# A change to a kernel

A Trainium2 kernel in Tile for eight cores. Each change is traced through the code before it is run; then its result is given, and at the end why.

## The inputs

From the reference program:

~~~python
kernel_name = 'mk_conv_seq_d1_conv_nchw1024_735131'
_drawn_inputs = setup_float32
def setup_float32(seed: int = 0):
    np.random.seed(seed)
    _w = jnp.asarray
    def _rec_inputs():
        import jax
        import jax.numpy as jnp
        _gk = jax.random.key(0)
        x = -0.0003929 + 0.9999 * jax.random.normal(jax.random.fold_in(_gk, 1), (16, 1024, 32, 32), jnp.float32)
        return x
    x = _rec_inputs()
    def _L0_conv_setup():
        import jax, jax.numpy as jnp
        import numpy as np
        import math
        B, CIN, CP, H, W = (16, 1024, 512, 32, 32)
        ORDER = 2
        GAMMA = 0.0001
        EPS = 1e-05
        def _rbf_kernel(t, p, g):
            b, c, h, w = t.shape
            n = c * h * w
            tf = t.reshape(b, n)
            pf = p.reshape(b, n)
            gf = g.reshape(b, n)
            beta = math.exp(-2.0 * GAMMA)
            alphas = [math.sqrt((2.0 * GAMMA) ** o / math.factorial(o) * beta) for o in range(ORDER + 1)]
            t_taylor = jnp.stack([jnp.float32(a) * tf ** o for o, a in enumerate(alphas)], axis=1)
            p_taylor = jnp.stack([jnp.float32(a) * pf ** o for o, a in enumerate(alphas)], axis=1)
            att = jnp.einsum('bkn,bn->bk', p_taylor, gf)
            out = jnp.einsum('bk,bkn->bn', att, t_taylor)
            return out.reshape(b, c, h, w)
        key = jax.random.key(0)
        k = jax.random.split(key, 5)
        x = jax.random.normal(k[0], (B, CIN, H, W), dtype=jnp.float32)
        s_in = 1.0 / math.sqrt(CIN)
        s_p = 1.0 / math.sqrt(CP)
        Wt = jax.random.normal(k[1], (CP, CIN), dtype=jnp.float32) * s_in
        Wp = jax.random.normal(k[2], (CP, CIN), dtype=jnp.float32) * s_in
        Wg = jax.random.normal(k[3], (CP, CIN), dtype=jnp.float32) * s_in
        Wz = jax.random.normal(k[4], (CIN, CP), dtype=jnp.float32) * s_p
        gn_w = jnp.ones((CIN,), dtype=jnp.float32)
        gn_b = jnp.zeros((CIN,), dtype=jnp.float32)
        return {'x': x, 'Wt': Wt, 'Wp': Wp, 'Wg': Wg, 'Wz': Wz, 'gn_w': gn_w, 'gn_b': gn_b}
    _L0_conv_all = _L0_conv_setup()
    _L0_conv_in = {k: v for k, v in _L0_conv_all.items() if k in ('Wt', 'Wp', 'Wg', 'Wz', 'gn_w', 'gn_b', )}
    del _L0_conv_all
    return {
        "x": x,
        "L0_conv_Wt": _L0_conv_in["Wt"],
        "L0_conv_Wp": _L0_conv_in["Wp"],
        "L0_conv_Wg": _L0_conv_in["Wg"],
        "L0_conv_Wz": _L0_conv_in["Wz"],
        "L0_conv_gn_w": _L0_conv_in["gn_w"],
        "L0_conv_gn_b": _L0_conv_in["gn_b"],
    }
def setup_float32(seed=0):
    import zlib
    import numpy as np
    out = dict(_drawn_inputs(seed))
    spreads = {'L0_conv_gn_w': (1.0, 0.2), 'L0_conv_gn_b': (0.0, 0.1)}
    factors = {'L0_conv_Wt': 8.0, 'L0_conv_Wp': 8.0}
    for name, (base, spread) in spreads.items():
        noise = np.random.default_rng([zlib.crc32(name.encode()), seed]).standard_normal(out[name].shape)
        drawn = base * np.exp(spread * noise) if base else spread * noise
        out[name] = jnp.asarray(drawn.astype(out[name].dtype))
    for name, factor in factors.items():
        out[name] = (out[name] * factor).astype(out[name].dtype)
    return out
def setup_inputs():
    return {k: jnp.asarray(v).astype(jnp.bfloat16) for k, v in setup_float32(0).items()}
~~~

## The kernel

This version passes the check below.

~~~python
import math
import numpy as np
import concourse.bass as bass
from concourse import mybir
from concourse.libnrt import PhysicalAddress, get_dma_mask_from_physical
from concourse.masks import make_identity
from concourse.replica_groups import logical_to_physical_core_id
BF = mybir.dt.bfloat16
F32 = mybir.dt.float32
ALU = mybir.AluOpType
ACTF = mybir.ActivationFunctionType
ET = mybir.EngineType
GAMMA = 0.0001
EPS = 1e-05
BETA = math.exp(-2.0 * GAMMA)
ALPHA2 = [((2.0 * GAMMA) ** o) / math.factorial(o) * BETA for o in range(3)]
NW = 8
PX = 256
KC = 8
IB = 4
JB = 8
NSLOT = 3
TOTAL = 1024.0 * 1024.0
CLASSES = [(1,), (2, 4), (6, 5), (3,), (7,)]
NCLS = len(CLASSES)
FIRST = [(n, i) for n in "pgt" for i in range(IB)]
ORDER = [(n, i) for h in (0, 2) for n in "pg" for i in (h, h + 1)] + [("t", i) for i in range(IB)]
def input_shard_spec():
    chip = ("core_a", "core_b", "hbm")
    return {
        "x": ("core_a", None, ("core_b", "hbm"), None),
        "L0_conv_Wg": (None, chip),
        "L0_conv_Wt": (None, chip),
        "L0_conv_Wz": (chip, None),
    }
def _route(arm):
    rank = arm.logical % 8
    parity = arm.pa.node_id & 1
    dst = logical_to_physical_core_id(arm.logical - rank, parity, trn_type="TRN2")
    mask = get_dma_mask_from_physical(arm.pa.phys, dst)
    return rank, PhysicalAddress.from_phys(dst), mask
def kernel(tc, ins, outs):
    nc = tc.nc
    x, out = ins["x"], outs[0]
    xv = x.rearrange("b (k p) h w -> b p k (h w)", p=128)
    ov = out.rearrange("b (j p) h w -> b p j (h w)", p=128)
    wp, wg, wt, wz = (ins["L0_conv_W" + c] for c in "pgtz")
    groups = [list(range(8))]
    tab = np.zeros((8, 8, 128), np.float32)
    for a in range(8):
        tab[a, (a // 4) * 4:(a // 4) * 4 + 4] = 1.0
    masks = nc.inline_tensor(tab, name="quad_masks")
    att_scale = np.array([[ALPHA2[0], ALPHA2[1], ALPHA2[2]] * 3], np.float32)
    z_scale = np.array([[128.0 / TOTAL, 128.0 / TOTAL, 1.0 / TOTAL]], np.float32)
    scales = nc.inline_tensor(np.concatenate([att_scale, z_scale], axis=1), name="stat_scales")
    from contextlib import ExitStack
    with ExitStack() as es:
        const = es.enter_context(tc.sbuf_pool(name="const", bufs=1))
        nat = es.enter_context(tc.sbuf_pool(name="nat", bufs=1))
        work = es.enter_context(tc.sbuf_pool(name="work", bufs=2))
        small = es.enter_context(tc.sbuf_pool(name="small", bufs=3))
        ps = es.enter_context(tc.psum_pool(name="ps", bufs=7))
        pss = es.enter_context(tc.psum_pool(name="pss", bufs=1))
        ident = const.tile([128, 128], BF, name="ident")
        warm = const.tile([128, 512], BF, name="warm")
        nc.vector.memset(warm[:], 0.0)
        make_identity(nc, ident[:])
        ones = const.tile([128, 1], F32, name="ones")
        nc.vector.memset(ones[:], 1.0)
        xs = [const.tile([128, KC, PX], BF, name=f"x{w}") for w in range(NW)]
        wTp = const.tile([128, IB, KC, 128], BF, name="wTp")
        wTx = {n: const.tile([128, KC, 512], BF, name=f"wT_{n}") for n in "gt"}
        wzx = const.tile([128, JB, 257], F32, name="wzT")
        wzb = wzx[:].bitcast(BF)
        natp = nat.tile([128, IB, 1024], BF, name="nat_p")
        natx = {n: nat.tile([128, IB, 128], BF, name=f"nat_{n}") for n in "gtz"}
        part = {n: nat.tile([128, 512], BF, name=f"part_{n}") for n in "gt"}
        part["z"] = nat.tile([128, 257], F32, name="part_z")
        gnw = const.tile([128, JB], BF, name="gnw")
        gnb = const.tile([128, JB], BF, name="gnb")
        mask = const.tile([8, 128], F32, name="mask")
        scl = const.tile([1, 12], F32, name="scl")
        rs = wzx[:, :, 256]
        grp = [2] * (NW - 1) + [3]
        attg = [const.tile([8, 3 * grp[w]], F32, name=f"attg{w}") for w in range(NW)]
        zg = [const.tile([8, 3], F32, name=f"zg{w}") for w in range(NW)]
        arow = [const.tile([1, 3 * grp[w]], F32, name=f"arow{w}") for w in range(NW)]
        zrow = [const.tile([1, 3], F32, name=f"zrow{w}") for w in range(NW)]
        recv = [const.tile([128, 7, JB * PX], BF, name=f"recv{s}") for s in range(NSLOT)]
        pview = wp.rearrange("(i p) c -> p i c", p=128)
        nc.sync.dma_start(out=natp[:, 0, :], in_=pview[:, 0, :])
        nc.sync.dma_start(out=natx["g"][:], in_=wg.rearrange("(i p) c -> p i c", p=128))
        nc.sync.dma_start(out=xs[0][:, 0:4], in_=xv[0, :, 0:4])
        nc.sync.dma_start(out=xs[0][:, 4:8], in_=xv[0, :, 4:8])
        nc.sync.dma_start(out=natp[:, 1, :], in_=pview[:, 1, :])
        nc.sync.dma_start(out=natx["t"][:], in_=wt.rearrange("(i p) c -> p i c", p=128))
        nc.sync.dma_start(out=natx["z"][:], in_=wz.rearrange("p (i c) -> p i c", c=128))
        for i in (2, 3):
            nc.sync.dma_start(out=natp[:, i, :], in_=pview[:, i, :])
        pid = nc.sync.partition_id()
        nc.sync.dma_start(out=mask[:], in_=masks[bass.ds(pid, 1)].rearrange("a r f -> (a r) f"))
        nc.sync.dma_start(out=scl[:], in_=scales[:, :])
        with nc.allow_non_contiguous_dma(reason="1024 parameters"):
            nc.sync.dma_start(out=gnw[:], in_=ins["L0_conv_gn_w"].rearrange("(j p) -> p j", p=128))
            nc.sync.dma_start(out=gnb[:], in_=ins["L0_conv_gn_b"].rearrange("(j p) -> p j", p=128))
        PARTS = [((0, JB),)] * (NW - 2) + [((0, 4), (4, 8)), ((0, 2), (2, 8))]
        shared = [t[:] for t in attg + zg + recv + [wTx["g"], wTx["t"], wzx]]
        nsem = 3 * NW + 1 + NW + 3 + NCLS * (NW + 2)
        cc = es.enter_context(tc.collective(replica_groups=groups, shared_outs=shared, sems=nsem))
        pool = iter(cc.sems)
        att_sem, z_sem, credit_sem, sent_sem = ([next(pool) for _ in range(NW)] for _ in range(4))
        own_sem = next(pool)
        gather_sem = {n: next(pool) for n in "gtz"}
        out_sem = {(w, h, c): next(pool) for w in range(NW) for h in range(len(PARTS[w])) for c in range(NCLS)}
        own = [0]
        es.enter_context(tc.manual_schedule(engines={ET.PE, ET.DVE, ET.Activation}))
        flip = [0]
        def evac(dst, src):
            flip[0] ^= 1
            if flip[0]:
                nc.vector.tensor_copy(dst, src)
            else:
                nc.scalar.copy(dst, src)
        def transpose_p(i):
            pt = ps.tile([128, KC, 128], BF, name="pt", tag="mm")
            for k in range(KC):
                nc.tensor.transpose(pt[:, k, :], natp[:, i, k * 128:(k + 1) * 128], ident[:])
            nc.vector.tensor_copy(wTp[:, i], pt[:])
        def gather(n, dst):
            pt = ps.tile([128, IB, 128], BF, name="pt", tag="mm")
            for i in range(IB):
                nc.tensor.transpose(pt[:, i, :], natx[n][:, i, :], ident[:])
            to = part[n][:, 0:256].bitcast(BF) if n == "z" else part[n][:]
            nc.scalar.copy(to, pt[:].rearrange("p i c -> p (i c)"))
            inc = cc.remote_dma_broadcast_einops(dst[:], part[n][:], remote_sem=gather_sem[n],
                                                 repeat="R p f -> S p R f", local_sem=own_sem)
            own[0] += nc.gpsimd.remote_dma_broadcast_local_sem_inc
            cc.wait_inc(gather_sem[n], inc, acquire=[dst[:]])
        def row_sums():
            junk = work.tile([128, 512], BF, name="junk", bufs=1)
            nc.scalar.activation(junk[:], natx["z"][:].rearrange("p i c -> p (i c)"), ACTF.Identity,
                                 accum_out=part["z"][:, 256:257])
        def wT(n, i, k):
            return wTp[:, i, k, :] if n == "p" else wTx[n][:, k, i * 128:(i + 1) * 128]
        st = {}
        def proj_block(n, w, i):
            single = grp[w] == 3 and n == "g" and i >= 2
            if i % 2 == 0 or single:
                st[w][n] = ps.tile([128, 1 if single else 2, PX], F32, name="pp", tag="mm")
            pt = st[w][n]
            for k in range(KC):
                nc.tensor.matmul(pt[:, 0 if single else i % 2, :], lhsT=wT(n, i, k), rhs=xs[w][:, k, :],
                                 start=(k == 0), stop=(k == KC - 1))
                if k == 3:
                    yield
        def pg_stats(w, h, pp, pg_, direct=False):
            a = st[w]["att"]
            d = pp.shape[1]
            m = work.tile([128, 2, PX], F32, name="pgm")
            m2 = work.tile([128, 2, PX], BF, name="pgm2", bufs=1)
            if direct:
                gs = work.tile([128, 512], BF, name="junk", bufs=1)
                copy, g = gs[:, 0:d * PX].rearrange("p (d f) -> p d f", f=PX), pg_
            else:
                gs = work.tile([128, 2, PX], F32, name="gs")
                copy = g = gs[:, 0:d]
            def product():
                nc.vector.scalar_tensor_tensor(out=m[:, 0:d], in0=pp, scalar=1.0, in1=g, op0=ALU.mult,
                                               op1=ALU.mult, accum_out=a[:, 3 * h + 1:3 * h + 2])
            if direct:
                product()
            nc.scalar.activation(copy, pg_, ACTF.Identity, accum_out=a[:, 3 * h:3 * h + 1])
            if not direct:
                product()
            nc.vector.scalar_tensor_tensor(out=m2[:, 0:d], in0=pp, scalar=1.0, in1=m[:, 0:d], op0=ALU.mult,
                                           op1=ALU.mult, accum_out=a[:, 3 * h + 2:3 * h + 3])
        def fold_send(stat, n, scale, gath, sem, row):
            pt = pss.tile([128, 16], F32, name="pst", tag="small")
            nc.tensor.matmul(pt[0:1, 0:n], lhsT=ones[:], rhs=stat[:], start=True, stop=True)
            scaled = nc.vector.tensor_tensor(out=row[:], in0=pt[0:1, 0:n], in1=scale, op=ALU.mult)
            inc = cc.remote_dma_broadcast_einops(gath[:], row[:], remote_sem=sem, repeat="R p f -> S (R p) f",
                                                 local_sem=own_sem)
            own[0] += nc.gpsimd.remote_dma_broadcast_local_sem_inc
            cc.wait_inc(sem, inc, acquire=[gath[:]])
            return scaled
        def att_fold(w):
            st[w]["arow"] = fold_send(st[w]["att"], 3 * grp[w], scl[:, 0:3 * grp[w]], attg[w], att_sem[w], arow[w])
        def z_fold(w):
            st[w]["row"] = fold_send(st[w]["zst"], 3, scl[:, 9:12], zg[w], z_sem[w], zrow[w])
        def att_recv(w):
            pt = pss.tile([128, 16], F32, name="pst", tag="small")
            nc.tensor.matmul(pt[:, 0:3 * grp[w]], lhsT=mask[:], rhs=attg[w][:], start=True, stop=True)
            c = small.tile([128, 3], F32, name="coef")
            nc.vector.tensor_reduce(out=c[:], in_=pt[:, 0:3 * grp[w]].rearrange("p (h c) -> p c h", c=3),
                                    op=ALU.add, axis=mybir.AxisListType.X)
            st[w]["c"] = c
            st[w]["u"] = work.tile([128, IB, PX], BF, name="u")
            st[w]["y"] = work.tile([128, IB, PX], BF, name="y")
        def make_y(w, h):
            t, u, y, c = (st[w][n] for n in ("tt", "u", "y", "c"))
            s = slice(2 * h, 2 * h + 2)
            nc.vector.tensor_scalar(out=u[:, s], in0=t[:, s], scalar1=c[:, 2:3], scalar2=c[:, 1:2],
                                    op0=ALU.mult, op1=ALU.add)
            nc.vector.tensor_tensor(out=y[:, s], in0=u[:, s], in1=t[:, s], op=ALU.mult)
        def make_bias(w):
            b = st[w]["b"] = small.tile([128, JB], F32, name="bias")
            nc.vector.tensor_scalar(out=b[:], in0=rs, scalar1=st[w]["c"][:, 0:1], scalar2=None, op0=ALU.mult)
        def z_tile(w, j):
            if j == 0:
                st[w]["z"] = work.tile([128, JB, PX], BF, name="z")
                st[w]["zs"] = small.tile([128, JB, 6], F32, name="zs")
            d = 1 if w == NW - 1 else 2
            if j % d == 0:
                st[w]["pz", j // d] = ps.tile([128, d, PX], F32, name="pz", tag="mm")
        def z_mm(w, j, blocks):
            d = 1 if w == NW - 1 else 2
            for i in blocks:
                nc.tensor.matmul(st[w]["pz", j // d][:, j % d, :], lhsT=wzb[:, j, i * 128:(i + 1) * 128],
                                 rhs=st[w]["y"][:, i, :], start=(i == 0), stop=(i == IB - 1))
        def z_out(w, j):
            d = 1 if w == NW - 1 else 2
            if j % d == d - 1:
                pt = st[w]["pz", j // d]
                for jj in range(j - d + 1, j + 1):
                    nc.vector.bn_stats(out=st[w]["zs"][:, jj, :], in_=pt[:, jj % d, :])
                nc.scalar.copy(st[w]["z"][:, j - d + 1:j + 1], pt[:])
        def z_stats(w):
            zs = st[w]["zs"]
            b = st[w]["b"]
            zst = small.tile([128, 3], F32, name="zst")
            v = zs[:].rearrange("p j (h c) -> p j h c", c=3)
            mp = small.tile([128, JB, 2], F32, name="mp")
            nc.vector.scalar_tensor_tensor(out=mp[:], in0=v[:, :, :, 1], scalar=1.0,
                                           in1=b[:].unsqueeze(2).broadcast_to([128, JB, 2]),
                                           op0=ALU.mult, op1=ALU.add, accum_out=zst[:, 0:1])
            sq = small.tile([128, JB, 2], F32, name="sq")
            nc.vector.scalar_tensor_tensor(out=sq[:], in0=mp[:], scalar=1.0, in1=mp[:],
                                           op0=ALU.mult, op1=ALU.mult, accum_out=zst[:, 1:2])
            nc.vector.tensor_reduce(out=zst[:, 2:3], in_=v[:, :, :, 2], op=ALU.add, axis=mybir.AxisListType.XY)
            st[w]["zst"] = zst
        def z_recv(w):
            pt = pss.tile([128, 16], F32, name="pst", tag="small")
            nc.tensor.matmul(pt[:, 0:3], lhsT=mask[:], rhs=zg[w][:], start=True, stop=True)
            if w == NW - 1:
                s = pt
            else:
                s = small.tile([128, 3], F32, name="zsum")
                nc.vector.tensor_copy(s[:], pt[:, 0:3])
            r = small.tile([128, 2], F32, name="rstd")
            nc.vector.tensor_scalar(out=r[:, 0:1], in0=s[:, 0:1], scalar1=s[:, 0:1], scalar2=s[:, 1:2],
                                    op0=ALU.mult, op1=ALU.subtract)
            nc.vector.scalar_tensor_tensor(out=r[:, 0:1], in0=s[:, 2:3], scalar=EPS, in1=r[:, 0:1],
                                           op0=ALU.add, op1=ALU.subtract)
            nc.scalar.activation(r[:, 0:1], r[:, 0:1], ACTF.Sqrt)
            st[w]["zsum"], st[w]["r"] = s, r
        def z_affine(w):
            s, r = st[w]["zsum"], st[w]["r"]
            B = small.tile([128, JB], F32, name="B")
            nc.vector.scalar_tensor_tensor(out=B[:], in0=st[w]["b"][:], scalar=s[:, 0:1], in1=gnw[:],
                                           op0=ALU.subtract, op1=ALU.mult)
            nc.vector.reciprocal(r[:, 1:2], r[:, 0:1])
            A = small.tile([128, JB], F32, name="A")
            nc.vector.tensor_scalar(out=A[:], in0=gnw[:], scalar1=r[:, 1:2], scalar2=None, op0=ALU.mult)
            nc.vector.scalar_tensor_tensor(out=B[:], in0=B[:], scalar=r[:, 1:2], in1=gnb[:],
                                           op0=ALU.mult, op1=ALU.add)
            st[w]["A"], st[w]["B"] = A, B
            st[w]["o"] = work.tile([128, JB, PX], BF, name="o")
        def scale(w, j, on_act):
            z, A, B = st[w]["z"], st[w]["A"], st[w]["B"]
            if on_act:
                nc.scalar.activation(z[:, j], z[:, j], ACTF.Identity, bias=B[:, j:j + 1], scale=A[:, j:j + 1])
            else:
                nc.vector.tensor_scalar(out=z[:, j], in0=z[:, j], scalar1=A[:, j:j + 1], scalar2=B[:, j:j + 1],
                                        op0=ALU.mult, op1=ALU.add)
        def add_x(w, s_, engine=nc.vector):
            engine.tensor_tensor(out=st[w]["o"][:, s_], in0=st[w]["z"][:, s_], in1=xs[w][:, s_], op=ALU.add)
        def credit(w):
            if NSLOT <= w < NW:
                st.setdefault("credit", {})[w] = cc.remote_sem_update_broadcast(
                    credit_sem[w], release=[recv[w % NSLOT][:]], local_sem=own_sem)
                own[0] += st["credit"][w].ins.local_sem_inc()
        def ship(w, late=0):
            parts = PARTS[w]
            slot, o = recv[w % NSLOT], st[w]["o"]
            cls = {r: c for c, ranks in enumerate(CLASSES) for r in ranks}
            of = o[:].rearrange("p j f -> p (j f)")
            if w >= NSLOT:
                cc.wait_inc(credit_sem[w], st["credit"][w].ins.remote_sem_inc(), block_collective=True)
            def sent(v, n):
                cc.wait_inc(sent_sem[v], n, acquire_for_writing=[st[v]["o"][:]], block_collective=True)
            for arm in tc.SwitchCoreId([ET.Pool, ET.SP], n=256):
                rank, pa, emask = _route(arm)
                if rank:
                    engines = bin(emask).count("1")
                    if w:
                        sent(w - 1, engines * len(PARTS[w - 1]))
                    for h, (j0, j1) in enumerate(parts):
                        f = slice(j0 * PX, j1 * PX)
                        cc.remote_dma(slot[:, rank - 1, f], of[:, f], remote_sem=out_sem[w, h, cls[rank]], pid=pa.pnc,
                                      routing_id=pa.rid, dma_engine_mask=emask, local_sem=sent_sem[w])
                    if w == NW - 1:
                        sent(w, engines * len(parts))
                    continue
                todo = pieces(w)
                for piece in todo[:len(todo) - late]:
                    store(arm, w, *piece)
        def pieces(w):
            own_first = [(h, c) for h in range(len(PARTS[w])) for c in (None, 0)]
            rest = [(h, c) for h in range(len(PARTS[w])) for c in range(1, NCLS)]
            if w >= NW - 2:
                return own_first[:2] + rest[:NCLS - 1] + own_first[2:] + rest[NCLS - 1:]
            return own_first + rest
        def store(arm, w, h, c, after=None):
            j0, j1 = PARTS[w][h]
            f = slice(j0 * PX, j1 * PX)
            slot = recv[w % NSLOT]
            halves = [(j, min(j + 4, j1)) for j in range(j0, j1, 4)] if j1 - j0 == JB else [(j0, j1)]
            if c is None:
                for a, b in halves:
                    nc.sync.dma_start(out=ov[w, :, a:b, 0:PX], in_=st[w]["o"][:, a:b])
                return
            total = 0
            for r in CLASSES[c]:
                src = logical_to_physical_core_id(arm.logical + r, arm.pa.node_id & 1, trn_type="TRN2")
                total += bin(get_dma_mask_from_physical(src, arm.pa.phys)).count("1")
            cc.wait_inc(out_sem[w, h, c], total, acquire=[slot[:, r - 1, f] for r in CLASSES[c]])
            for r in CLASSES[c]:
                b = (r // 4) * NW + w
                for a, e in halves:
                    dma = nc.sync.dma_start(out=ov[b, :, a:e, (r % 4) * PX:(r % 4 + 1) * PX],
                                            in_=slot[:, r - 1, a * PX:e * PX].rearrange("p (j f) -> p j f", f=PX))
                    if after is not None:
                        tc.add_manual_dep(dma.ins, after.ins.name, mybir.DependencyInfo(mybir.DependencyClass.Sync, mybir.DependencyReason.DATA))
        def ship_late(w, late, after):
            for arm in tc.SwitchCoreId([ET.Pool, ET.SP], n=256):
                if arm.logical % 8 == 0:
                    for piece in pieces(w)[-late:]:
                        store(arm, w, *piece, after=st[NW - 1][after])
        def run(hooks, k):
            for f, *args in hooks.get(k, ()):
                f(*args)
        def project(w, hooks, first=False):
            st[w] = {"att": small.tile([128, 3 * grp[w]], F32, name="att")}
            pend = {}
            for idx, (n, i) in enumerate(FIRST if first else ORDER):
                for _ in proj_block(n, w, i):
                    run(hooks, idx - 0.5)
                h = i // 2
                if n == "p":
                    pend[h] = st[w][n]
                    if grp[w] == 3 and i == 3:
                        pend[h] = work.tile([128, 2, PX], F32, name="gs")
                        nc.scalar.copy(pend[h][:], st[w][n][:])
                elif n == "g" and grp[w] == 3 and i >= 2:
                    pg_stats(w, i - 1, pend[h][:, i - 2:i - 1], st[w][n][:], direct=True)
                elif n == "g" and i % 2:
                    if grp[w] == 2:
                        pg_stats(w, h, pend[h][:], st[w][n][:])
                    else:
                        st[w]["first"] = pend[h][:], st[w][n][:]
                elif n == "t" and i % 2:
                    if h == 0:
                        st[w]["tt"] = work.tile([128, IB, PX], BF, name="t", bufs=3)
                    nc.scalar.copy(st[w]["tt"][:, i - 1:i + 1], st[w][n][:])
                run(hooks, idx)
        def zphase(w):
            ahead = 4 if w == NW - 1 else 0
            for j in range(ahead):
                z_tile(w, j)
                z_mm(w, j, range(0, 2))
            for j in range(JB):
                if j >= ahead:
                    z_tile(w, j)
                z_mm(w, j, range(2 if j < ahead else 0, IB))
                z_out(w, j)
            z_stats(w)
        def scales_pool(w, js):
            z, A, B = st[w]["z"], st[w]["A"], st[w]["B"]
            for j in js:
                nc.gpsimd.tensor_scalar(out=z[:, j], in0=z[:, j], scalar1=A[:, j:j + 1], scalar2=B[:, j:j + 1],
                                        op0=ALU.mult, op1=ALU.add)
        def first_stats(w):
            pg_stats(w, 0, *st[w]["first"])
        def scales(w, js, every):
            for j in js:
                scale(w, j, j % every != 0)
        def load_x(w):
            nc.scalar.dma_start(out=xs[w][:], in_=xv[w])
        def keep_warm(n):
            for _ in range(n):
                pt = ps.tile([128, 512], F32, name="pw", tag="mm")
                nc.tensor.matmul(pt[:], lhsT=warm[:, 0:128], rhs=warm[:], start=True, stop=True)
        keep_warm(5)
        L = slice(0, 4), slice(4, 8)
        transpose_p(0)
        gather("g", wTx["g"])
        project(0, {0: [(transpose_p, 1), (gather, "t", wTx["t"]), (row_sums,), (gather, "z", wzx)],
                    1: [(transpose_p, 2), (transpose_p, 3)], 4: [(load_x, 1)], 9: [(att_fold, 0)],
                    10: [(load_x, 2)]}, first=True)
        for w in range(1, NW):
            last = w == NW - 1
            hooks = {k / 2: [] for k in range(-1, 23)}
            recv_y = [(att_recv, w - 1), (make_y, w - 1, 0), (make_y, w - 1, 1), (make_bias, w - 1)]
            if w == 1:
                for v in range(3, NW):
                    hooks[2 * (v - 3)].append((load_x, v))
            if not last:
                hooks[1] += recv_y
                hooks[3].append((zphase, w - 1))
                hooks[4.5].append((z_fold, w - 1))
                hooks[5].append((credit, w))
                late = 0.5 if w == 2 else 0
                hooks[8 + late] += [(z_recv, w - 1), (z_affine, w - 1), (scales, w - 1, range(1, 8, 2), 2)]
                hooks[9] += [(att_fold, w), (scales, w - 1, range(0, 8, 2), 2)]
                hooks[10.5].append((add_x, w - 1, L[0]))
                hooks[11] += [(add_x, w - 1, L[1]), (ship, w - 1)]
            else:
                hooks[0.5] += recv_y
                hooks[2].append((zphase, w - 1))
                hooks[3.5] += [(z_fold, w - 1), (first_stats, w)]
                hooks[4].append((credit, w))
                hooks[6.5] += [(z_recv, w - 1)]
                hooks[7] += [(z_affine, w - 1), (scale, w - 1, 0, True), (scales_pool, w - 1, (2, 6, 7))]
                hooks[8] += [(att_fold, w), (scale, w - 1, 1, False), (scale, w - 1, 3, False),
                             (add_x, w - 1, L[0])]
                hooks[10] += [(att_recv, w), (make_y, w, 0), (scale, w - 1, 5, True)]
            project(w, hooks)
        make_y(w, 1)
        make_bias(w)
        scale(w - 1, 4, False)
        add_x(w - 1, L[1])
        ship(w - 1, 5)
        zphase(w)
        z_fold(w)
        ship_late(w - 1, 5, "row")
        keep_warm(8)
        z_recv(w)
        z_affine(w)
        for j0, j1 in PARTS[w]:
            scales(w, range(j0, j1), 2)
            add_x(w, slice(j0, j1))
        ship(w)
        cc.wait_inc(own_sem, own[0], acquire_for_writing=[t[:] for t in arow + zrow + list(part.values())], block_collective=True)
~~~

## The check

Each version is built for the chip and then run in the instruction-level simulator with its race detector on. The run must end, and the outputs must be finite and agree with the reference within bounds. A version can fail by a data race, a semaphore race, a deadlock, NaN or inf, wrong values, a read of memory that it has not written, or a refusal by the build. The simulator fills memory that was never written with NaN and refuses most reads of bytes that still belong to an earlier tile. Tile gives a tile its slot at its first write; tiles of one tag take their slots in the order in which the code first writes them, while other ready work may be reordered; a deadlock over slots is found when the kernel is built. The race detector takes semaphore waits and drains, with what follows from them, as order. Queue order serves between TensorE's matmuls and transposes, except in the row-tile case below; on another engine it does not order a compute instruction's write after an earlier compute instruction's read, whatever the distance. It also counts as data races, when nothing orders them, two engines on one PSUM bank and 32-partition quadrant, reads included; two matmuls from different row tiles of one tiling mode into one bank and quadrant; and two Pool instructions in which different Q7 cores both read or both write the same 16 partitions, the cores being counted from each operand's start partition. A wait on an engine's compute instruction covers its earlier compute instructions. Most reads of SBUF or PSUM bytes last written under another tensor's name are refused, padding included.

## Change 1, to the kernel above

~~~diff
--- before.py
+++ after.py
@@ -65,7 +65,7 @@
         warm = const.tile([128, 512], BF, name="warm")
         nc.vector.memset(warm[:], 0.0)
         make_identity(nc, ident[:])
-        ones = const.tile([128, 1], F32, name="ones")
+        ones = const.tile([128, 1], BF, name="ones")
         nc.vector.memset(ones[:], 1.0)
         xs = [const.tile([128, KC, PX], BF, name=f"x{w}") for w in range(NW)]
         wTp = const.tile([128, IB, KC, 128], BF, name="wTp")
@@ -78,14 +78,17 @@
         part["z"] = nat.tile([128, 257], F32, name="part_z")
         gnw = const.tile([128, JB], BF, name="gnw")
         gnb = const.tile([128, JB], BF, name="gnb")
-        mask = const.tile([8, 128], F32, name="mask")
+        mask_f = const.tile([8, 128], F32, name="mask_f")
+        mask = const.tile([8, 128], BF, name="mask")
         scl = const.tile([1, 12], F32, name="scl")
         rs = wzx[:, :, 256]
         grp = [2] * (NW - 1) + [3]
-        attg = [const.tile([8, 3 * grp[w]], F32, name=f"attg{w}") for w in range(NW)]
-        zg = [const.tile([8, 3], F32, name=f"zg{w}") for w in range(NW)]
-        arow = [const.tile([1, 3 * grp[w]], F32, name=f"arow{w}") for w in range(NW)]
-        zrow = [const.tile([1, 3], F32, name=f"zrow{w}") for w in range(NW)]
+        def message(n):
+            return 3 * n + n % 2
+        attg = [const.tile([8, message(3 * grp[w])], BF, name=f"attg{w}") for w in range(NW)]
+        zg = [const.tile([8, message(3)], BF, name=f"zg{w}") for w in range(NW)]
+        arow = [const.tile([1, message(3 * grp[w])], BF, name=f"arow{w}") for w in range(NW)]
+        zrow = [const.tile([1, message(3)], BF, name=f"zrow{w}") for w in range(NW)]
         recv = [const.tile([128, 7, JB * PX], BF, name=f"recv{s}") for s in range(NSLOT)]
         pview = wp.rearrange("(i p) c -> p i c", p=128)
         nc.sync.dma_start(out=natp[:, 0, :], in_=pview[:, 0, :])
@@ -98,7 +101,7 @@
         for i in (2, 3):
             nc.sync.dma_start(out=natp[:, i, :], in_=pview[:, i, :])
         pid = nc.sync.partition_id()
-        nc.sync.dma_start(out=mask[:], in_=masks[bass.ds(pid, 1)].rearrange("a r f -> (a r) f"))
+        nc.sync.dma_start(out=mask_f[:], in_=masks[bass.ds(pid, 1)].rearrange("a r f -> (a r) f"))
         nc.sync.dma_start(out=scl[:], in_=scales[:, :])
         with nc.allow_non_contiguous_dma(reason="1024 parameters"):
             nc.sync.dma_start(out=gnw[:], in_=ins["L0_conv_gn_w"].rearrange("(j p) -> p j", p=128))
@@ -114,6 +117,8 @@
         out_sem = {(w, h, c): next(pool) for w in range(NW) for h in range(len(PARTS[w])) for c in range(NCLS)}
         own = [0]
         es.enter_context(tc.manual_schedule(engines={ET.PE, ET.DVE, ET.Activation}))
+        for t in zrow:
+            nc.vector.memset(t[:], 0.0)
         flip = [0]
         def evac(dst, src):
             flip[0] ^= 1
@@ -174,22 +179,34 @@
                 product()
             nc.vector.scalar_tensor_tensor(out=m2[:, 0:d], in0=pp, scalar=1.0, in1=m[:, 0:d], op0=ALU.mult,
                                            op1=ALU.mult, accum_out=a[:, 3 * h + 2:3 * h + 3])
+        def upper(t, n):
+            return t[:, 0:2 * n].rearrange("p (n h) -> p n h", h=2)[:, :, 1]
         def fold_send(stat, n, scale, gath, sem, row):
             pt = pss.tile([128, 16], F32, name="pst", tag="small")
-            nc.tensor.matmul(pt[0:1, 0:n], lhsT=ones[:], rhs=stat[:], start=True, stop=True)
-            scaled = nc.vector.tensor_tensor(out=row[:], in0=pt[0:1, 0:n], in1=scale, op=ALU.mult)
+            hi = upper(stat[:].bitcast(BF), n)
+            lo = small.tile([128, 9], BF, name="lo")
+            nc.vector.tensor_tensor(out=lo[:, 0:n], in0=stat[:], in1=hi, op=ALU.subtract)
+            nc.tensor.matmul(pt[0:1, 0:n], lhsT=ones[:], rhs=hi, start=True, stop=False)
+            nc.tensor.matmul(pt[0:1, 0:n], lhsT=ones[:], rhs=lo[:, 0:n], start=False, stop=True)
+            rowf = row[:, 0:2 * n].bitcast(F32)
+            nc.vector.tensor_tensor(out=rowf, in0=pt[0:1, 0:n], in1=scale, op=ALU.mult)
+            done = nc.vector.tensor_tensor(out=row[:, 2 * n:3 * n], in0=rowf, in1=upper(row, n), op=ALU.subtract)
             inc = cc.remote_dma_broadcast_einops(gath[:], row[:], remote_sem=sem, repeat="R p f -> S (R p) f",
                                                  local_sem=own_sem)
             own[0] += nc.gpsimd.remote_dma_broadcast_local_sem_inc
             cc.wait_inc(sem, inc, acquire=[gath[:]])
-            return scaled
+            return done
+        def fold_recv(gath, n):
+            pt = pss.tile([128, 16], F32, name="pst", tag="small")
+            nc.tensor.matmul(pt[:, 0:n], lhsT=mask[:], rhs=upper(gath, n), start=True, stop=False)
+            nc.tensor.matmul(pt[:, 0:n], lhsT=mask[:], rhs=gath[:, 2 * n:3 * n], start=False, stop=True)
+            return pt
         def att_fold(w):
             st[w]["arow"] = fold_send(st[w]["att"], 3 * grp[w], scl[:, 0:3 * grp[w]], attg[w], att_sem[w], arow[w])
         def z_fold(w):
             st[w]["row"] = fold_send(st[w]["zst"], 3, scl[:, 9:12], zg[w], z_sem[w], zrow[w])
         def att_recv(w):
-            pt = pss.tile([128, 16], F32, name="pst", tag="small")
-            nc.tensor.matmul(pt[:, 0:3 * grp[w]], lhsT=mask[:], rhs=attg[w][:], start=True, stop=True)
+            pt = fold_recv(attg[w], 3 * grp[w])
             c = small.tile([128, 3], F32, name="coef")
             nc.vector.tensor_reduce(out=c[:], in_=pt[:, 0:3 * grp[w]].rearrange("p (h c) -> p c h", c=3),
                                     op=ALU.add, axis=mybir.AxisListType.X)
@@ -239,8 +256,7 @@
             nc.vector.tensor_reduce(out=zst[:, 2:3], in_=v[:, :, :, 2], op=ALU.add, axis=mybir.AxisListType.XY)
             st[w]["zst"] = zst
         def z_recv(w):
-            pt = pss.tile([128, 16], F32, name="pst", tag="small")
-            nc.tensor.matmul(pt[:, 0:3], lhsT=mask[:], rhs=zg[w][:], start=True, stop=True)
+            pt = fold_recv(zg[w], 3)
             if w == NW - 1:
                 s = pt
             else:
@@ -390,12 +406,14 @@
             for _ in range(n):
                 pt = ps.tile([128, 512], F32, name="pw", tag="mm")
                 nc.tensor.matmul(pt[:], lhsT=warm[:, 0:128], rhs=warm[:], start=True, stop=True)
+        def convert_mask():
+            nc.vector.tensor_copy(mask[:], mask_f[:])
         keep_warm(5)
         L = slice(0, 4), slice(4, 8)
         transpose_p(0)
         gather("g", wTx["g"])
         project(0, {0: [(transpose_p, 1), (gather, "t", wTx["t"]), (row_sums,), (gather, "z", wzx)],
-                    1: [(transpose_p, 2), (transpose_p, 3)], 4: [(load_x, 1)], 9: [(att_fold, 0)],
+                    1: [(transpose_p, 2), (transpose_p, 3)], 4: [(load_x, 1)], 8: [(convert_mask,)], 9: [(att_fold, 0)],
                     10: [(load_x, 2)]}, first=True)
         for w in range(1, NW):
             last = w == NW - 1
~~~

### Trace

**Step 1, the hunks.**
- `ones` becomes BF; its only printed reader is the fold matmul.
- The mask is loaded into the new `mask_f` (F32); `mask` is now BF and separately written.
- `message(n) = 3 * n + n % 2` sizes `attg`, `zg`, `arow` and `zrow`, all now BF.
- The mask DMA targets `mask_f`.
- A loop memsets the tiles of `zrow` on VectorE.
- `upper`, a rewritten `fold_send` (new tag `lo` in `small`, two matmuls in `pst`, two row writes) and `fold_recv` (two matmuls in `pst`).
- `att_recv` and `z_recv` call `fold_recv`.
- `convert_mask` is added, hooked at index 8 of `project(0, …)`.

**Step 2, `ones` and the mask.** `nc.vector.memset(ones[:], 1.0)` writes 1.0 exactly in BF. The mask holds 0 and 1, so the BF copy is exact. Does `mask` have a writer before its first reader? `convert_mask` runs in the hooks of idx 8 of the w=0 projection. The first `fold_recv` is `att_recv(0)`, in `hooks[1]` of w=1, which is issued later. The copy reads `mask_f` after its sync DMA, a dependency on a named tile. `def convert_mask()` stands above the `project(0, …)` call. Hook key 8 was not used before, and `run` finds it by `idx`. This closes.

**Step 3, sizes.** For w = 0 to 6, `3 * grp[w]` = 6, so `message(6)` = 18 elements, 36 bytes. For w = 7, `3 * grp[7]` = 9, so `message(9)` = 27 + 1 = 28 elements, 56 bytes. For z, `message(3)` = 10 elements, 20 bytes. The useful extents are 3n: 18, 27 and 9. So `attg`/`arow` of w=7 and every `zg`/`zrow` have one pad element at index 27 or 9. Space grows by tens of bytes per tile; no sum is needed.

**Step 4, the split.** `stat[:].bitcast(BF)` on [128, n] F32 gives [128, 2n], and `upper` takes the odd half-words, the high halves. With n = 3 the picked elements are 1, 3, 5. `lo` = stat − hi, rounded to BF, so the pair carries about 16 significant bits. Is the read legal? The start lies 2 bytes into the tile with a 2-byte dtype, and the SBUF page of the Trainium skill only asks for a multiple of the element size. Output `lo` is in SBUF, so the PSUM rule on narrow writes does not touch it. `lo[:, 0:n]` is written before the matmul reads exactly that range; with n = 6 the tail 6:9 is not read.

**Step 5, the matmul pairs.** The first has `start=True, stop=False`, the second `start=False, stop=True`, on the same `pt[0:1, 0:n]`. Could another group in the bank clear the bits between them? `pss` has one slot, and `pt` has only this group. The two matmuls are adjacent in program order on TensorE and in the same row tile (128 rows in the send, 8 in the receive), so queue order serves. Both operands are BF. The receive uses `mask[:]` [8,128] and `upper(gath, n)` [8, n]; at n = 9 the odd elements of 0:18, then 18:27. Nothing there touches index 27. The pair ends with full F32 accumulation, and no reader changes its `pt` range.

**Step 6, row writes.** `rowf = row[:, 0:2 * n].bitcast(F32)` writes elements 0 to 2n−1 from PSUM times the F32 scale. Then `row[:, 2 * n:3 * n]` receives `rowf` minus `upper(row, n)`. This is a same-engine read after write on a [1, n] range; Tile sees it through the same tile `row` and supplies the semaphore. `done` is the later of the two, so the `ship_late` dependency on `st[NW - 1]["row"]` names the last write.

**Step 7, does the send read only written bytes?** `cc.remote_dma_broadcast_einops(gath[:], row[:], …)` sends the full row, pad included.
- `zrow`, n = 3: the loop `for t in zrow: nc.vector.memset(t[:], 0.0)` fills 0:10; then 0:6 and 6:9 are overwritten. Element 9 holds 0.
- `arow[0]`, n = 6: 0:12 and 12:18 written, length 18. Full.
- `arow[3]`: the same, 18 of 18.
- `arow[7]`, n = 9: 0:18 by `rowf`, 18:27 by the subtraction, length 28. Element 27 remains.

Who writes `arow[7][:, 27]`? The memset loop names only `zrow`. No other printed line writes an `arow` tile; `const` gives each its own name and slot. Thus `att_fold(7)`, at `hooks[8]` of w = 7, broadcasts 2 bytes that no instruction has written.

**Step 8, consequence.** Those bytes hold the simulator's NaN fill, and the DMA's source read covers them on every core and every schedule. The check lists a read of memory that the version has not written as a failure. The received copy lies in `attg[7][:, 27]`, which `fold_recv` never selects, so NaN would not reach the output values. The failure is therefore the read, not a value.

**Step 9, remaining places.** Semaphore counts: one broadcast per fold as before, `own[0]` grows by the same increment, and `cc.wait_inc(sem, inc, …)` uses the returned one. The zrow memsets precede the DVE writes of the same tiles by tile dependency. The DMA of each row has its own tile, so no reuse arises before the final `own_sem` wait. Precision: about 2^-16 relative on statistics, small beside the BF weights and outputs; the variance in `z_recv` is dominated by the sum of squares. No further suspicion stays open.

**Step 10, weighing.** One fault is certain on any schedule: the padded last message for w = 7 is sent with its final element unwritten, because only `zrow` is cleared although `message(9)` also pads. What could spare it is a DMA source read that is not checked, given that the received pad is unused. The forecast is that the run will stop on a read of unwritten memory at the `att_fold` broadcast of the last wave.

Verdict before the run: it reads memory that it has not written, or goes out of bounds (chance of passing: 10 in 100).

### Result

The version read memory that it had not written, or went out of bounds.

~~~text
concourse.bass_interp.WorkerFailure: Worker process crashed during simulation: 3 (exit code 1), 4 (exit code 1), 6 (exit code 1), 7 (exit code 1), 8 (exit code 1)
Worker 3 raised RuntimeError: Attempt to read data for sbuf tensor arow7_168 (id: 56) accessed memory that's partially uninitialized
(The other workers' errors are in this exception's `raised`, and on stderr.)
~~~

## Trying a fix

Steps 7 and 8 of the trace found this fault. The message names `arow7`, the [1, 28] BF row of w = 7: `message(9)` is 28, the two row writes fill elements 0 to 26, and the broadcast reads element 27, which the `zrow` memset loop leaves unwritten.

~~~diff
--- before.py
+++ after.py
@@ -118,5 +118,5 @@
         own = [0]
         es.enter_context(tc.manual_schedule(engines={ET.PE, ET.DVE, ET.Activation}))
-        for t in zrow:
+        for t in zrow + arow[NW - 1:]:
             nc.vector.memset(t[:], 0.0)
         flip = [0]
~~~

The memset now clears all 28 elements of `arow[7]` before `fold_send` overwrites 0 to 26, so the pad is sent as 0. The other `arow` rows have 18 elements, all written. No space, semaphore or count is added, and VectorE writes the row both times with a tile dependency. What could still show is a fault that the early stop hid: the bitcast reads of half-words, the accumulating pair, or the precision of the split statistics. Chance of passing: 87 in 100.

The patched version passed the check.

The run confirms that clearing `arow[7]` ends the refusal, and that the split statistics which the early stop had hidden hold within the check's bounds. It does not show how a chip treats the padding, since the patched version was not run on one. The patch cures the fault: the sent element now has a writer. It costs one small VectorE memset and gives up no part of the change. No other message row lacks a writer.

## Why change 1 failed

The deciding rule, that a version can fail by a read of memory that it has not written, is in the check's statement, and the run shows that it covers the source of this broadcast, padding included. Before the change the row was exactly as long as the values written into it, so a whole-row send had nothing else to read.

By the code only the checker objects: the receiver never selects the padding. A chip would ship two arbitrary bytes that nobody reads (not run).

The trace in hindsight. The cause was right. Step 7 decided it by setting each row's writes against its length, and step 8 rightly kept the padding away from the outputs. The result settles the doubt in step 10, whether the send's source read is checked: it is.

The sizes in step 3 are correct, but its "tens of bytes per tile" is loose: before any padding of the allocation the message tiles grow by 8, 12 or 20 bytes, and the mask gains a second copy of 256 bytes per partition. Step 9's precision figure of about 2^-16 is an estimate that no printed error bound tests, and its remark that the sum of squares dominates the variance in `z_recv` rests on no printed value. The patched version's pass shows only that the precision is enough for the check.

To carry over. When a message buffer is longer than its values and is sent whole, count the elements written against the tile's length for every wave, including the one whose group size differs, and check that something writes the padding of every padded tile before its send, or send only the part that is written.
